# A change to a kernel

A Trainium2 kernel in raw Bass. Each change is traced through the code before it is run; then its result is given, and at the end why.

## The inputs

From the reference program:

~~~python
kernel_name = 'mk_prb_d1_jaxref_r8_3e673c'
~~~

The reference program's inputs, by name, type and shape:

~~~text
L0_attn_x: float32 [8, 512, 128]
L0_attn_ln_g: float32 [128]
L0_attn_ln_b: float32 [128]
L0_attn_combine_w: float32 [128, 256]
L0_attn_combine_b: float32 [128]
L0_attn_f_in_w: float32 [512, 128]
L0_attn_f_conv_w: float32 [256, 4]
L0_attn_f_conv_b: float32 [256]
L0_attn_f_x_w: float32 [40, 256]
L0_attn_f_dt_w: float32 [256, 8]
L0_attn_f_dt_b: float32 [256]
L0_attn_f_A_log: float32 [256, 16]
L0_attn_f_D: float32 [256]
L0_attn_f_out_w: float32 [128, 256]
L0_attn_b_in_w: float32 [512, 128]
L0_attn_b_conv_w: float32 [256, 4]
L0_attn_b_conv_b: float32 [256]
L0_attn_b_x_w: float32 [40, 256]
L0_attn_b_dt_w: float32 [256, 8]
L0_attn_b_dt_b: float32 [256]
L0_attn_b_A_log: float32 [256, 16]
L0_attn_b_D: float32 [256]
L0_attn_b_out_w: float32 [128, 256]
L0_ffn_router_w: float32 [8, 128]
L0_ffn_gate_w: float32 [8, 352, 128]
L0_ffn_up_w: float32 [8, 352, 128]
L0_ffn_down_w: float32 [8, 128, 352]
~~~

## The kernel

This version passes the check below. Parts that the changes do not touch are left out, as marked.

~~~python
import concourse.bass as bass
from concourse import mybir
from contextlib import ExitStack
F32 = mybir.dt.float32
I32 = mybir.dt.int32
U32 = mybir.dt.uint32
ALU = mybir.AluOpType
ACT = mybir.ActivationFunctionType
AX_X = mybir.AxisListType.X
P = 128
NB, L, H = 8, 512, 128
KB = L // P
NBLK = NB * KB
DI, DS, DR, NTAP = 256, 16, 8, 4
NDBC = DR + 2 * DS
G, DD = 4, 32
R = DS // G
J = DI // DD
RH = 2
NSTEP = J * R // RH
UNITS = 2 * NB
E, IF, IFP = 8, 352, 384
NCH = IFP // P
NTILE = NBLK + E - 1
EPS = 1e-5
LAST = UNITS * NSTEP
NP = 3
NA, NH = 3, 10
LEAD = 4
LATE = 2
NW, ND = 2, 2
SILU_SET, EXP_SET = "silu_and_others", "natural_log_exp_and_others"
C_ON_DVE = (LAST - 5, LAST - 3, LAST - 1)
C_ID, C_TRI, C_SEL, C_IOTA, C_THR, C_NOTFIRST, C_TILE = 0, 128, 256, 288, 296, 328, 584
C_SPREAD = C_TILE + NTILE
C_END = C_SPREAD + 4 * P
NCOL = 14
def front_step(v, k):
    return NSTEP * v + k
def fronts(m, k):
    return [v for v in range(1, UNITS) if front_step(v, k) == m]
def turns(m, k):
    return [b for b in range(1, NB) if NSTEP * 2 * b + k == m]
def ln_step(c, part):
    return part - 1 if c == 0 else 2 * (c - 1) + (0, 2, 3, 4, 5)[part]
def norms(m, part):
    return [c for c in range(NB) if ln_step(c, part) == m]
R0 = ln_step(NB - 1, 4) + 1
F0 = R0 + 20
G0 = F0 + 15 * NTILE // 4 + 17
def tiles_at(m, k, more=0):
    return [n for n in range(NTILE + more) if F0 + 15 * n // 4 + k == m]
def gather_step(b):
    return G0 + 5 * b if b >= NB - LATE else max(G0 + 5 * b, NSTEP * (2 * b + 2) + 14)
def gathers(m, k):
    return [b for b in range(NB) if gather_step(b) + k == m]
def out_step(b, k):
    s0 = NSTEP * (2 * b + 1)
    if b < NB - 1:
        return s0 + NSTEP + (12, 12, 13, 13, 12, 14, 15)[k]
    return s0 + (16, 16, 17, NSTEP + 6, 16, NSTEP + 6, NSTEP + 6)[k]
STEPS = max(LAST + 6, out_step(NB - 1, 6) + 1, gather_step(NB - 1) + 9)
def place(s):
    return s // 4, s % 2, (s // 2) % 2
def c_on_pool(m):
    return m + 1 - sum(x <= m for x in C_ON_DVE)
def c_on_dve(m):
    return sum(x <= m for x in C_ON_DVE)
def mamba_moe_kernel(nc, x, in_wT, conv_wT, x_wT, dt_wT, A_log, out_w, comb_wT, comb_b,
                     col_vectors, router_wT, gate_up, down, consts, out):
    ctx = ExitStack()
    with ctx:
        def sb(name, shape, dt=F32):
            return ctx.enter_context(nc.sbuf_tensor(name, shape, dt))
        def sem(name):
            return ctx.enter_context(nc.semaphore(name))
        def sems(name, n):
            return [sem(f"{name}{i}") for i in range(n)]
        def dram(name, shape, dt=F32):
            return nc.dram_tensor(name, shape, dt, kind="Internal").ap()
# ... lines 81 to 86 left out
        def by_batch(t, b):
            return t.rearrange("(b k p) h -> b p k h", b=NB, p=P)[b]
        cst = sb("cst", [P, C_END])
        ones = sb("ones", [P, P])
        neg_half = sb("neg_half", [P, 1])
        w_in = sb("w_in", [P, 2, NTAP + 1, DI])
        w_x = sb("w_x", [P, 2, 2, NDBC])
        w_dt = sb("w_dt", [DR, 2, DI])
        diag_D = sb("diag_D", [P, P])
        w_out = sb("w_out", [P, 2, 2, H])
# ... lines 97 to 104 left out
        rstd = sb("rstd", [P, NB, 2, KB])
        shift = sb("shift", [P, NB, 2, KB])
        xnT = sb("xnT", [P, L])
        xpad = sb("xpad", [P, L + 6])
        xi = sb("xi", [P, 2, 2, L])
        tmpA = sb("tmpA", [P, 2, L])
        tmpB = sb("tmpB", [P, 2, L])
        du = sb("du", [P, 3, L])
        zs = sb("zs", [P, 2, 2, L])
# ... lines 114 to 135 left out
        def bank(name):
            return ctx.enter_context(nc.psum_tensor(name, [P, 512], F32))
        Y, F, M = bank("y"), bank("front"), bank("moe")
        in_b = ctx.enter_context(nc.psum_tensor("in_b", [P, R + 1, L], F32))
# ... lines 140 to 142 left out
        def spread(j):
            return cst[:, C_SPREAD + j % 4 * P:C_SPREAD + (j % 4 + 1) * P]
# ... lines 145 to 150 left out
        def conv_bias(d, h):
            return cols[:, 2 * d + h:2 * d + h + 1]
        def dt_bias(d, h):
            return cols[:, 4 + 2 * d + h:5 + 2 * d + h]
        def scratch(i, n=NBLK * E):
            return gu_w[:, i // 3, :, :].rearrange("p a b -> p (a b)")[:, (i % 3) * 256:(i % 3) * 256 + n]
# ... lines 157 to 172 left out
        pe_wout, pe_xn_turned, pe_logits, pe_x_turned = sem("pe_wout"), sem("pe_xn_turned"), sem("pe_logits"), sem("pe_x_turned")
        pe_in, pe_z, pe_dbc, pe_dt = sem("pe_in"), sem("pe_z"), sem("pe_dbc"), sem("pe_dt")
        pe_first, pe_du, pe_y, pe_out = sem("pe_first"), sem("pe_du"), sem("pe_y"), sem("pe_out")
        pe_route, pe_xs, pe_gate, pe_up, pe_down = sem("pe_route"), sem("pe_xs"), sem("pe_gate"), sem("pe_up"), sem("pe_down")
        act_xnT, act_logits, act_xpad = sem("act_xnT"), sem("act_logits"), sem("act_xpad")
        act_xn, act_xn2 = sem("act_xn"), sem("act_xn2")
        act_xin, act_xi, act_z, act_zs = sem("act_xin"), sem("act_xi"), sem("act_z"), sem("act_zs")
        act_dbc, act_dt = sem("act_dbc"), sem("act_dt")
        act_exp, act_log, act_A, act_decay = sem("act_exp"), sem("act_log"), sem("act_A"), sem("act_decay")
        act_first, act_thf, act_xsT, act_ys = sem("act_first"), sem("act_thf"), sem("act_xsT"), sem("act_ys")
        act_y, act_D, act_up, act_out = sem("act_y"), sem("act_D"), sem("act_up"), sem("act_out")
        dve_const, dve_win, dve_diag, dve_wout = sem("dve_const"), sem("dve_win"), sem("dve_diag"), sem("dve_wout")
        dve_norm, dve_shift = sem("dve_norm"), sem("dve_shift")
        dve_delta, dve_du = sem("dve_delta"), sem("dve_du")
        dve_mult, dve_scan, dve_C, dve_gated = sem("dve_mult"), sem("dve_scan"), sem("dve_C"), sem("dve_gated")
        dve_sum, dve_route = sem("dve_sum"), sem("dve_route")
        dve_late = sem("dve_late")
        pool_zero, pool_rstd, pool_base, pool_fin = sem("pool_zero"), sem("pool_rstd"), sem("pool_base"), sem("pool_fin")
        pool_delta, pool_du, pool_C = sem("pool_delta"), sem("pool_du"), sem("pool_C")
        pool_gated, pool_acted, pool_sum = sem("pool_gated"), sem("pool_acted"), sem("pool_sum")
        pool_late = sem("pool_late")
        N_PREFIX = 6
        N_POS, N_TILE_EXPERT = 19, 22
        def wait_delta(e, v, h):
            if v == 0:
                e.wait_ge(dve_delta, h + 1)
            else:
                e.wait_ge(pool_delta, 2 * (v - 1) + h + 1)
        def wait_du(e, v, h):
            if v == 0:
                e.wait_ge(dve_du, h + 1)
            else:
                e.wait_ge(pool_du, 2 * (v - 1) + h + 1)
        def wait_gated(e, i):
            if i < 2 * UNITS - 1:
                e.wait_ge(pool_gated, i + 1)
            else:
                e.wait_ge(dve_gated, 1)
        def wait_sum(e, b):
            if b < NB - 1:
                e.wait_ge(pool_sum, b + 1)
            else:
                e.wait_ge(dve_sum, 1)
        def du_slot(v, h):
            return 1 + v % 2 if h else 0
        def wait_c(e, m):
            e.wait_ge(pool_C, c_on_pool(m))
            if c_on_dve(m):
                e.wait_ge(dve_C, c_on_dve(m))
        def wait_pair(e, q):
            if q == 0:
                e.wait_ge(act_first, 2)
            else:
                e.wait_ge(in_pair[q % NP], 32 * ((q - 1) // NP + 1 if q % NP else q // NP))
        def sync_program(e):
# ... lines 228 to 239 left out
            def store_norm(c):
                e.wait_ge(act_xn, c + 1)
                e.dma_start(by_batch(xn_d, c), xn[:, :, :]).then_inc(out_xn, 16)
            def store_base(c):
                e.wait_ge(pool_base, c + 1)
                e.dma_start(by_batch(base_d, c), xin[:, c % 2, :, :]).then_inc(out_base[c % 2], 16)
            def load_again(b):
                e.wait_ge(pe_x_turned, b)
                e.dma_start(xn2[:, :, :], by_batch(x, b)).then_inc(in_again, 16)
            def store_dbc(v):
                e.wait_ge(act_dbc, v + 1)
                if v >= 2:
                    e.wait_ge(in_bc[v % 2], 32 * (v // 2))
                e.dma_start(dbc_d[v % 2], dbc[:, :]).then_inc(out_dbc, 16)
            def load_bc(v):
                k = v % 2
                e.wait_ge(out_dbc, 16 * (v + 1))
                if v == 1:
                    e.wait_ge(dve_win, 4)
                if v >= 2:
                    e.wait_ge(dve_mult, NSTEP * (v - 1))
                    wait_c(e, NSTEP * (v - 1) - 1)
                for dst, row in ((B_rep, DR), (C_rep, DR + DS)):
                    e.dma_start(dst[:, k, :, :].rearrange("p r t -> p (r t)"),
                                dbc_d[k, row:row + DS, :].rearrange("(g r) t -> g (r t)", g=G)
                                .unsqueeze(0).broadcast_to([DD, G, R * L])).then_inc(in_bc[k], 16)
            def load_pair(v, p):
                q = 4 * v + p
                wait_delta(e, v, p // 2)
                if q >= NP:
                    e.wait_ge(act_decay, 4 * (q - NP) + 4)
                for j in range(2):
                    c = (2 * p + j) % 4 * DD
                    e.dma_start(delta_rep[:, q % NP, j, :], tmpA[c:c + DD, p // 2, :]
                                .unsqueeze(1).broadcast_to([DD, G, L])).then_inc(in_pair[q % NP], 16)
# ... lines 275 to 279 left out
            def clear_sorted(n):
                w = min(KB, NTILE - n)
                if n == 0:
                    e.wait_ge(pool_zero, 1)
                e.dma_start(flat[:, n:n + w, :],
                            up_f[:, :, :].rearrange("p a c -> p (a c)")[:, 0:w * H].rearrange(
                                "p (n h) -> p n h", h=H)).then_inc(out_clear, 16)
            for m in range(STEPS):
# ... lines 288 to 298 left out
                    store_dbc(v)
                for v in fronts(m, -9):
                    load_bc(v)
                for v in fronts(m, -6):
                    load_pair(v, 0)
                for v in fronts(m, -5):
                    load_pair(v, 1)
                for v in fronts(m, -2):
                    load_pair(v, 2)
                if s == 2 and u < UNITS:
                    load_pair(u, 3)
                for c in norms(m, 1):
                    store_norm(c)
                for c in norms(m, 2):
                    store_base(c)
                if s == NSTEP - 2 and u % 2 == 1:
                    b = u // 2
# ... lines 316 to 322 left out
                        dst = out if b >= NB - LATE else attn_d
                        e.dma_start(by_batch(dst, b), base_in[:, :, :]).then_inc(out_attn, 16)
                for c in range(NB):
                    if R0 + 2 + 2 * c == m:
                        e.wait_ge(out_xn, 16 * (c + 1))
                        if c >= 2:
                            e.wait_ge(out_sort[c % 2], 64 * (c // 2))
# ... lines 330 to 367 left out
            for k in range(2):
                e.wait_ge(out_fin[k], 16 * (NB - LATE) // 2)
        def tensor_program(e):
            def turn_xn(c):
                e.wait_ge(act_xn, c + 1)
                if c == 0:
                    e.wait_ge(act_first, 2)
                else:
                    e.wait_ge(act_logits, c)
                for k in range(KB):
                    i = e.transpose(M[:, k * P:(k + 1) * P], xn[:, k, :], ident)
                i.then_inc(pe_xn_turned, 1)
            def router(c):
                e.wait_ge(act_xnT, c + 1)
                for k in range(KB):
                    i = e.matmul(M[:, k * E:(k + 1) * E], xnT[:, k * P:(k + 1) * P], rw[:, :], start=True, stop=True)
                i.then_inc(pe_logits, 1)
            def turn_x(b):
                e.wait_ge(act_xn2, b + 1)
                if b == 0:
                    e.wait_ge(in_front, 64)
                else:
                    e.wait_ge(act_z, 2 * (2 * b - 1) + 2)
                    if b >= 2:
                        e.wait_ge(act_out, b - 1)
                for k in range(KB):
                    i = e.transpose(F[:, k * P:(k + 1) * P], xn2[:, k, :], ident)
                i.then_inc(pe_x_turned, 1)
            def in_proj(v, h, part):
                b, d = divmod(v, 2)
                if part:
                    pass
                elif h and v:
                    e.wait_ge(act_xin, 2 * v - 1)
                elif d == 0 and h == 0:
                    e.wait_ge(act_xpad, b + 1)
                    if v == 0:
                        e.wait_ge(dve_win, 2)
                elif v:
                    if v == 1:
                        e.wait_ge(dve_win, 4)
                    e.wait_ge(act_z, 2 * (v - 1) + 2)
                for k in range(2 * part, 2 * part + 2):
                    at = k if d == 0 else 2 * (NTAP - 1) - k
                    i = e.matmul((M if v == 0 and h else F)[:, :], w_in[:, d, k, h * P:(h + 1) * P], xpad[:, at:at + L],
                                 start=(k == 0), stop=(k == NTAP - 1))
                if part:
                    i.then_inc(pe_in, 1)
            def z_proj(v, h):
                b, d = divmod(v, 2)
                if h:
                    e.wait_ge(act_z, 2 * v + 1)
                elif v:
                    e.wait_ge(act_dt, 2 * v + 2)
                else:
                    e.wait_ge(act_first, 2)
                e.matmul(F[:, :], w_in[:, d, NTAP, h * P:(h + 1) * P], xpad[:, 3:3 + L],
                         start=True, stop=True).then_inc(pe_z, 1)
            def x_proj(v):
                d = v % 2
                e.wait_ge(act_xi, 2 * v + 2)
                if v == 0:
                    e.wait_ge(in_rest, 112)
                for h in range(2):
                    i = e.matmul(F[0:NDBC, :], w_x[:, d, h, :], xi[:, v % 2, h, :], start=(h == 0), stop=(h == 1))
                i.then_inc(pe_dbc, 1)
            def dt_proj(v, h):
                d = v % 2
                if h and v:
                    e.wait_ge(act_dt, 2 * v + 1)
                else:
                    e.wait_ge(act_dbc, v + 1)
                e.matmul((M if v == 0 and h else F)[:, :], w_dt[:, d, h * P:(h + 1) * P], dbc[0:DR, :], start=True, stop=True).then_inc(pe_dt, 1)
            def spread_du(v, j):
                wait_du(e, v, j // 4)
                if J * v + j >= 2:
                    e.wait_ge(dve_scan, 2 * (J * v + j - 1))
                e.matmul(in_b[:, R * (j % 2), :], spread(j), du[:, du_slot(v, j // 4), :],
                         start=True, stop=True).then_inc(pe_du, 1)
            def first_pair():
                e.wait_ge(in_back, 48)
                wait_delta(e, 0, 0)
                e.wait_ge(act_dt, 2)
                for j in range(2):
                    e.matmul((F, M)[j][:, :], spread(j), tmpA[:, 0, :], start=True, stop=True).then_inc(pe_first, 1)
            def first_skip():
                e.wait_ge(dve_diag, 1)
                e.wait_ge(dve_wout, 1)
                e.matmul(Y[:, :], diag_D[:, :], xi[:, 0, 0, :], start=True, stop=False, skip_group_check=True)
            def sum_states(u, p, rh):
                m = NSTEP * u + 4 * p
                if m and p % 2 == 0 and rh == 0:
                    e.wait_ge(act_D, 2 * u + p // 2)
                wait_c(e, m + 2 + rh)
                for r in range(RH):
                    for w in range(2):
                        c = (2 * p + w) % 4
                        i = e.matmul(Y[c * DD:(c + 1) * DD, :], sel, hs[:, (m + 2 * w + rh) % NH, r * L:(r + 1) * L],
                                     start=False, stop=(rh == 1 and r == RH - 1), skip_group_check=True)
                if rh:
                    i.then_inc(pe_y, 1)
            def bias_mm(b):
                if b < NB - 1:
                    e.wait_ge(act_z, 2 * (2 * b + 3) + 2)
                else:
                    e.wait_ge(act_out, NB - 1)
                if b == 0:
                    e.wait_ge(dve_const, 1)
                e.matmul(F[:, :].rearrange("p (k h) -> p k h", k=KB), ones[0:1, :],
                         comb_bias[:, :].unsqueeze(1).broadcast_to([1, KB, H]),
                         start=True, stop=False, skip_group_check=True)
            def out_mm(b, q):
                wait_gated(e, 4 * b + q)
                for k in range(KB):
                    i = e.matmul(F[:, k * H:(k + 1) * H], yg[:, q // 2, q % 2, k * P:(k + 1) * P],
                                 w_out[:, q // 2, q % 2, :], start=False, stop=(q == 3), skip_group_check=True)
                i.then_inc(pe_out, 1)
# ... lines 485 to 490 left out
            for d in range(2):
                for h in range(2):
                    i = e.matmul(Y[:, (2 * d + h) * H:(2 * d + h + 1) * H], outw_t[:, d, h * P:(h + 1) * P],
                                 combw_t[:, d, :], start=True, stop=True)
            i.then_inc(pe_wout, 1)
            x_proj(0)
            dt_proj(0, 0)
            dt_proj(0, 1)
            first_pair()
            spread_du(0, 0)
            first_skip()
            for m in range(STEPS):
                u, s = divmod(m, NSTEP)
                if m % 2 and m + 1 < LAST:
# ... lines 505 to 528 left out
                if m >= 8 and m - 8 < LAST and (m - 8) % 4 == 0:
                    u2, s2 = divmod(m - 8, NSTEP)
                    sum_states(u2, s2 // 4, 1)
                for c in norms(m, 2):
                    turn_xn(c)
                for c in norms(m, 3):
                    router(c)
                for b in turns(m, -17):
                    turn_x(b)
                if m < 2:
                    z_proj(0, m)
                for v in fronts(m, -15):
                    in_proj(v, 0, 0)
                for v in fronts(m, -14):
                    in_proj(v, 0, 1)
                for v in fronts(m, -13):
                    in_proj(v, 1, 0)
                for v in fronts(m, -12):
                    in_proj(v, 1, 1)
                for v in fronts(m, -11):
                    x_proj(v)
# ... lines 550 to 586 left out
        def scalar_program(e):
# ... lines 588 to 591 left out
            e.dma_start(combw_t, comb_wT).then_inc(in_rest, 16)
            e.dma_start(rw[:, :], router_wT).then_inc(in_rest, 16)
            e.dma_start(comb_bias[:, :], comb_b).then_inc(in_rest, 16)
            def normalize(dst, src, c, i, done):
                for k in range(KB):
                    o = e.activation(dst[:, k, :], src[:, k, :], ACT.Identity, scale=rstd[:, c, i, k:k + 1],
                                     bias=shift[:, c, i, k:k + 1])
                o.then_inc(done, 1)
            def norm_one(c):
                e.wait_ge(dve_shift, min(c, 1) + 1)
                e.wait_ge(in_x[c % 2], 16 * (c // 2 + 1))
                if c:
                    e.wait_ge(out_xn, 16 * c)
                    e.wait_ge(pe_xn_turned, c)
                    e.wait_ge(pool_base, c)
                normalize(xn, xin[:, c % 2, :, :], c, 0, act_xn)
            def norm_two(b):
                e.wait_ge(dve_shift, min(b, 1) + 1)
                if b == 0:
                    e.wait_ge(in_x[0], 16)
                else:
                    e.wait_ge(in_again, 16 * b)
                normalize(xn2, xn2 if b else xin[:, 0, :, :], b, 1, act_xn2)
            def turned_xn(c):
                e.wait_ge(pe_xn_turned, c + 1)
                e.copy(xnT[:, :], M[:, :]).then_inc(act_xnT, 1)
            def keep_logits(c):
                e.wait_ge(pe_logits, c + 1)
                e.copy(logits[:, c * KB:(c + 1) * KB, :].rearrange("p k e -> p (k e)"),
                       M[:, 0:KB * E]).then_inc(act_logits, 1)
            def turned_x(b):
                e.wait_ge(pe_x_turned, b + 1)
                if b == 0:
                    e.wait_ge(dve_const, 4)
                    e.wait_ge(in_front, 64)
                if b:
                    e.wait_ge(pe_z, 2 * (2 * b - 1) + 2)
                e.activation(xpad[:, 3:3 + L], F[:, :], ACT.Identity,
                             scale=cols[:, 12:13], bias=cols[:, 13:14]).then_inc(act_xpad, 1)
            def first_xi(h):
                e.wait_ge(pe_in, h + 1)
                e.activation(xi[:, 0, h, :], (F, M)[h][:, :], ACT.Silu, bias=conv_bias(0, h)).then_inc(act_xi, 1)
            def keep_xi(v, h):
                e.wait_ge(pe_in, 2 * v + h + 1)
                if v >= 2:
                    e.wait_ge(act_D, 2 * (v - 2) + 1)
                    wait_du(e, v - 2, 1)
                e.activation(xi[:, v % 2, h, :], F[:, :], ACT.Identity, bias=conv_bias(v % 2, h)).then_inc(act_xin, 1)
            def keep_z(v, h):
                e.wait_ge(pe_z, 2 * v + h + 1)
                if v >= 2:
                    wait_gated(e, 2 * (v - 2) + h)
                e.copy(zs[:, v % 2, h, :], F[:, :]).then_inc(act_z, 1)
            def silu(v):
                if v < UNITS:
                    e.wait_ge(act_xin, 2 * v)
                    t = xi[:, v % 2, :, :]
                    e.activation(t, t, ACT.Silu).then_inc(act_xi, 2)
                e.wait_ge(act_z, 2 * (v - 1) + 2)
                t = zs[:, (v - 1) % 2, :, :]
                e.activation(t, t, ACT.Silu).then_inc(act_zs, 2)
            def dbc_out(v):
                e.wait_ge(pe_dbc, v + 1)
                if v >= 1:
                    e.wait_ge(out_dbc, 16 * v)
                    e.wait_ge(pe_dt, 2 * v)
                e.copy(dbc[:, :], F[0:NDBC, :]).then_inc(act_dbc, 1)
            def dt_out(v, h):
                e.wait_ge(pe_dt, 2 * v + h + 1)
                if v >= 1:
                    wait_pair(e, 4 * (v - 1) + 2 * h)
                    wait_pair(e, 4 * (v - 1) + 2 * h + 1)
                t = M if v == 0 and h else F
                e.activation(tmpA[:, h, :], t[:, :], ACT.Relu, bias=dt_bias(v % 2, h))
                e.activation(tmpB[:, h, :], t[:, :], ACT.Abs, bias=dt_bias(v % 2, h)).then_inc(act_dt, 1)
            def softplus(v):
                e.wait_ge(act_dt, 2 * v + 2)
                e.activation(tmpB[:, :, :], tmpB[:, :, :], ACT.Exp, scale=-1.0).then_inc(act_exp, 1)
                e.wait_ge(act_exp, v + 1)
                for h in range(2):
                    e.activation(tmpB[:, h, :], tmpB[:, h, :], ACT.Ln, bias=1.0).then_inc(act_log, 1)
            def next_y(i):
                u, h = divmod(i, 2)
                e.wait_ge(pe_y, 2 * i + 2)
                if u >= 2:
                    e.wait_ge(pe_out, i - 3)
                e.copy(yg[:, u % 2, h, :], Y[:, :]).then_inc(act_y, 1)
                u, h = divmod(i + 1, 2)
                e.wait_ge(act_y, i + 1)
                e.wait_ge(act_xi, i + 2)
                e.activation(Y[:, :], xi[:, u % 2, h, :], ACT.Copy,
                             scale=cols[:, 8 + 2 * (u % 2) + h:9 + 2 * (u % 2) + h]).then_inc(act_D, 1)
            def decay(m):
                u, s = divmod(m, NSTEP)
                p, rh, jj = place(s)
                q, d = 4 * u + p, u % 2
                if s % 4 == 0:
                    wait_pair(e, q)
                if m == 0:
                    e.wait_ge(act_A, 2)
                    e.wait_ge(dve_const, 5)
                if m >= 2 * NA and m % 2 == 0:
                    e.wait_ge(dve_scan, m - 2 * NA + 2)
                src = delta_rep[:, q % NP, jj, 1:L] if d == 0 else delta_rep[:, q % NP, jj, 0:L - 1]
                for r in range(RH * rh, RH * rh + RH):
                    i = e.activation(dA[:, m // 2 % NA, r * L + 1:(r + 1) * L], src, ACT.Exp,
                                     scale=A_sb[:, d, 2 * p + jj, r:r + 1])
                i.then_inc(act_decay, 1)
            e.preload_act_table_set(SILU_SET)
            norm_two(0)
            turned_x(0)
            first_xi(0)
# ... lines 704 to 708 left out
            e.mul(A_sb[:, :, :, :], A_sb[:, :, :, :], -1.0).then_inc(act_A, 1)
            dbc_out(0)
            dt_out(0, 0)
            dt_out(0, 1)
            softplus(0)
            for j in range(2):
                e.wait_ge(pe_first, j + 1)
                e.copy(delta_rep[:, 0, j, :], (F, M)[j][:, :]).then_inc(act_first, 1)
            for m in range(LEAD):
                decay(m)
            for m in range(STEPS):
                if m < 2:
                    keep_z(0, m)
                for b in turns(m, -16):
                    turned_x(b)
                for v in fronts(m, -13):
                    keep_xi(v, 0)
                for v in range(1, UNITS + 1):
                    if front_step(v, -11) == m:
                        e.preload_act_table_set(SILU_SET)
                        if v < UNITS:
                            keep_xi(v, 1)
# ... lines 731 to 734 left out
                    dbc_out(v)
                for v in fronts(m, -9):
                    dt_out(v, 0)
                for v in fronts(m, -8):
                    dt_out(v, 1)
                    softplus(v)
                for v in fronts(m, -6):
                    keep_z(v, 0)
                for v in fronts(m, -5):
                    keep_z(v, 1)
                for c in norms(m, 3):
                    turned_xn(c)
                for c in norms(m, 4):
                    keep_logits(c)
                if m % 8 == 5 and 0 <= m // 8 - 1 < 2 * UNITS - 1:
                    next_y(m // 8 - 1)
# ... lines 751 to 771 left out
                if m == F0 + 6:
                    e.wait_ge(pe_xs, 1)
                    e.copy(xsT[:, 0, :], M[:, IFP:IFP + P]).then_inc(act_xsT, 1)
                for n in tiles_at(m, 9):
                    if (m + 11) % NSTEP:
                        e.preload_act_table_set(SILU_SET)
                    e.wait_ge(pe_gate, n + 1)
                    e.wait_ge(pe_xs, min(n + 2, NTILE))
                    if n >= 3:
                        e.wait_ge(pe_down, n - 2)
# ... lines 782 to 788 left out
                    decay(m + LEAD)
                for c in norms(m, 1):
                    norm_one(c)
                for b in turns(m, -18):
                    norm_two(b)
        def vector_program(e):
            def moments_of(first, n, rows, done):
                mom = moments[:, first:first + n, :, :]
                for k in range(n * KB):
                    o = e.bn_stats(stats[:, k, :], rows[:, k, :])
                o.then_inc(dve_norm, 1)
                e.wait_ge(dve_norm, done + 1)
                for k in range(n * KB):
                    o = e.bn_aggr(moments[:, first + k // KB, k % KB, :], stats[:, k, :])
                o.then_inc(dve_norm, 1)
                e.wait_ge(dve_norm, done + 2)
                e.tensor_scalar(rstd[:, first:first + n, 0, :], mom[:, :, :, 1], EPS, None, ALU.add).then_inc(dve_norm, 1)
                e.wait_ge(dve_norm, done + 3)
                e.scalar_tensor_tensor(rstd[:, first:first + n, 1, :], rstd[:, first:first + n, 0, :], EPS,
                                       mom[:, :, :, 1], ALU.mult, ALU.add).then_inc(dve_norm, 1)
            def shifts(first, n):
                e.wait_ge(pool_rstd, min(first, 1) + 1)
                for i in range(2):
                    o = e.scalar_tensor_tensor(shift[:, first:first + n, i, :], rstd[:, first:first + n, i, :], -1.0,
                                               moments[:, first:first + n, :, 0], ALU.mult, ALU.mult)
                o.then_inc(dve_shift, 1)
# ... lines 815 to 845 left out
            def times_C(m):
                u, s = divmod(m, NSTEP)
                p, rh, jj = place(s)
                e.wait_ge(dve_scan, m + 1)
                e.tensor_tensor(hs[:, m % NH, :], hs[:, m % NH, :],
                                C_rep[:, u % 2, RH * rh:RH * rh + RH, :].rearrange("p r t -> p (r t)"),
                                ALU.mult).then_inc(dve_C, 1)
            def last_gate():
                u, h = UNITS - 1, 1
                e.wait_ge(pe_y, 4 * UNITS)
                e.wait_ge(pe_out, 4 * (u // 2))
                e.tensor_tensor(yg[:, u % 2, h, :], Y[:, :], zs[:, u % 2, h, :], ALU.mult).then_inc(dve_gated, 1)
            def last_out():
                e.wait_ge(pe_out, 4 * NB)
                e.wait_ge(dve_late, 1)
                e.tensor_tensor(base_in[:, :, :].rearrange("p k h -> p (k h)"), F[:, :],
                                base_in[:, :, :].rearrange("p k h -> p (k h)"), ALU.add).then_inc(dve_sum, 1)
            def route():
# ... lines 864 to 919 left out
                e.wait_ge(dve_route, 21)
                e.tensor_scalar(ej_i[:, :], tmp[:, 0:NTILE], float(E - 1), None, ALU.min).then_inc(dve_route, 1)
            e.memset(ones[:, :], 1.0).then_inc(dve_const, 1)
            e.memset(neg_half[:, :], -0.5).then_inc(dve_const, 1)
            e.memset(xpad[:, 0:NTAP - 1], 0.0).then_inc(dve_const, 1)
            e.memset(xpad[:, L + NTAP - 1:], 0.0).then_inc(dve_const, 1)
            e.memset(dA[:, :, 0:R * L + 1:L], 0.0).then_inc(dve_const, 1)
            e.wait_ge(in_x[0], 16)
            moments_of(0, 1, xin[:, 0, :, :], 0)
            shifts(0, 1)
            def fold_conv(d):
                e.tensor_tensor(w_in[:, d, 0:NTAP, :],
                                inw_t[:, d, 0:DI].unsqueeze(1).broadcast_to([P, NTAP, DI]),
                                cwb[:, d, :, :], ALU.mult).then_inc(dve_win, 1)
                e.tensor_copy(w_in[:, d, NTAP, :], inw_t[:, d, DI:2 * DI]).then_inc(dve_win, 1)
# ... lines 935 to 938 left out
            fold_conv(1)
            e.wait_ge(in_all_x, 16)
            moments_of(1, NB - 1, x_rest, 4)
            e.wait_ge(pe_wout, 1)
            e.tensor_copy(w_out[:, :, :, :].rearrange("p d h o -> p (d h o)"), Y[:, :]).then_inc(dve_wout, 1)
            shifts(1, NB - 1)
            for h in range(2):
                e.wait_ge(act_log, h + 1)
                e.tensor_tensor(tmpA[:, h, :], tmpA[:, h, :], tmpB[:, h, :], ALU.add).then_inc(dve_delta, 1)
                e.wait_ge(dve_delta, h + 1)
                e.wait_ge(act_xi, h + 1)
                e.tensor_tensor(du[:, du_slot(0, h), :], tmpA[:, h, :], xi[:, 0, h, :], ALU.mult).then_inc(dve_du, 1)
            for m in range(STEPS):
                u, s = divmod(m, NSTEP)
                if m == LAST + 1:
                    b = NB - 1
                    e.wait_ge(in_gather[b % 2], 64 * (b // 2 + 1))
                    e.wait_ge(in_base, 16 * (b + 1))
# ... lines 957 to 972 left out
                    if m % 2 and x in (m - 1, m):
                        times_C(x)
        def gpsimd_program(e):
            def inverse_root(first, n):
                e.wait_ge(dve_norm, 4 * min(first, 1) + 4)
                if first == 0:
                    e.wait_ge(dve_const, 2)
                r = rstd[:, first:first + n, :, :].rearrange("p c i k -> p (c i k)")
                e.tensor_tensor(r, r, neg_half[:, :].broadcast_to([P, n * 2 * KB]), ALU.pow).then_inc(pool_rstd, 1)
            def add_base(c):
                e.wait_ge(act_xn, c + 1)
                if c == 0:
                    e.wait_ge(act_xn2, 1)
                e.tensor_tensor(xin[:, c % 2, :, :], xin[:, c % 2, :, :], xn[:, :, :], ALU.add).then_inc(pool_base, 1)
            inverse_root(0, 1)
            e.memset(up_f[:, :, :], 0.0).then_inc(pool_zero, 1)
            inverse_root(1, NB - 1)
            for m in range(STEPS):
                u, s = divmod(m, NSTEP)
                for c in norms(m, 1):
                    add_base(c)
                for h in range(2):
                    for v in fronts(m, -7 + h):
                        e.wait_ge(act_log, 2 * v + h + 1)
                        e.tensor_tensor(tmpA[:, h, :], tmpA[:, h, :], tmpB[:, h, :], ALU.add).then_inc(pool_delta, 1)
                        e.wait_ge(pool_delta, 2 * (v - 1) + h + 1)
                        e.wait_ge(act_xi, 2 * v + h + 1)
# ... lines 1000 to 1024 left out
                        e.tensor_tensor(t, t, xnT[:, :], ALU.add).then_inc(pool_sum, 1)
                for c in range(NB):
                    for k in range(KB):
                        if R0 + 3 + 2 * c + k // 2 == m:
                            if k == 0:
                                e.wait_ge(in_sort[c % 2], 16 * (c // 2 + 1))
                            if c == 0 and k == 0:
# ... lines 1032 to 1072 left out
def shape_constants():
# ... lines 1074 to 1080 left out
    c[:, C_NOTFIRST:C_NOTFIRST + E * NBLK] = np.tile(np.arange(NBLK) > 0, E)
# ... lines 1082 to 1084 left out
def kernel(**inputs):
# ... lines 1086 to 1089 left out
    def both(name, lay):
        return np.ascontiguousarray(np.stack([lay(a[f"L0_attn_{d}_{name}"]) for d in "fb"]))
    def halves(v):
        return v.reshape(2, P).T
# ... lines 1094 to 1119 left out
    for name, v in arrays.items():
        v = np.ascontiguousarray(v)
        fed["in_" + name] = v
        args.append(nc.dram_tensor("in_" + name, v.shape, mybir.dt.from_np(v.dtype), kind="ExternalInput").ap())
    out = nc.dram_tensor("out_0", (NBLK * P, H), F32, kind="ExternalOutput").ap()
# ... lines 1125 to 1128 left out
~~~

## The check

Each version is built for the chip and then run in the instruction-level simulator with its race detector on. The run must end, and the outputs must be finite and agree with the reference within bounds. A version can fail by a data race, a semaphore race, a deadlock, NaN or inf, wrong values, a read of memory that it has not written, or a refusal by the build. The simulator fills memory that was never written with NaN and refuses most reads of bytes that still belong to an earlier tile.

## Change 1, to the kernel above

~~~diff
--- before.py
+++ after.py
@@ -42,22 +42,22 @@
 def turns(m, k):
     return [b for b in range(1, NB) if NSTEP * 2 * b + k == m]
 def ln_step(c, part):
-    return part - 1 if c == 0 else 2 * (c - 1) + (0, 2, 3, 4, 5)[part]
+    return 3 * c + (-3, 0, 1, 2, 3, 4, 5)[part]
 def norms(m, part):
     return [c for c in range(NB) if ln_step(c, part) == m]
-R0 = ln_step(NB - 1, 4) + 1
-F0 = R0 + 20
+R0 = ln_step(NB - 1, 6) + 1
+F0 = R0 + 17
 G0 = F0 + 15 * NTILE // 4 + 17
 def tiles_at(m, k, more=0):
     return [n for n in range(NTILE + more) if F0 + 15 * n // 4 + k == m]
 def gather_step(b):
-    return G0 + 5 * b if b >= NB - LATE else max(G0 + 5 * b, NSTEP * (2 * b + 2) + 14)
+    return G0 + 5 * b - 1 if b >= NB - LATE else max(G0 + 5 * b, NSTEP * (2 * b + 2) + 14)
 def gathers(m, k):
     return [b for b in range(NB) if gather_step(b) + k == m]
 def out_step(b, k):
     s0 = NSTEP * (2 * b + 1)
     if b < NB - 1:
-        return s0 + NSTEP + (12, 12, 13, 13, 12, 14, 15)[k]
+        return s0 + NSTEP + (11, 11, 12, 12, 11, 13, 14)[k]
     return s0 + (16, 16, 17, NSTEP + 6, 16, NSTEP + 6, NSTEP + 6)[k]
 STEPS = max(LAST + 6, out_step(NB - 1, 6) + 1, gather_step(NB - 1) + 9)
 def place(s):
@@ -88,7 +88,6 @@
             return t.rearrange("(b k p) h -> b p k h", b=NB, p=P)[b]
         cst = sb("cst", [P, C_END])
         ones = sb("ones", [P, P])
-        neg_half = sb("neg_half", [P, 1])
         w_in = sb("w_in", [P, 2, NTAP + 1, DI])
         w_x = sb("w_x", [P, 2, 2, NDBC])
         w_dt = sb("w_dt", [DR, 2, DI])
@@ -175,7 +174,7 @@
         pe_first, pe_du, pe_y, pe_out = sem("pe_first"), sem("pe_du"), sem("pe_y"), sem("pe_out")
         pe_route, pe_xs, pe_gate, pe_up, pe_down = sem("pe_route"), sem("pe_xs"), sem("pe_gate"), sem("pe_up"), sem("pe_down")
         act_xnT, act_logits, act_xpad = sem("act_xnT"), sem("act_logits"), sem("act_xpad")
-        act_xn, act_xn2 = sem("act_xn"), sem("act_xn2")
+        act_rstd, act_xn, act_xn2 = sem("act_rstd"), sem("act_xn"), sem("act_xn2")
         act_xin, act_xi, act_z, act_zs = sem("act_xin"), sem("act_xi"), sem("act_z"), sem("act_zs")
         act_dbc, act_dt = sem("act_dbc"), sem("act_dt")
         act_exp, act_log, act_A, act_decay = sem("act_exp"), sem("act_log"), sem("act_A"), sem("act_decay")
@@ -187,7 +186,7 @@
         dve_mult, dve_scan, dve_C, dve_gated = sem("dve_mult"), sem("dve_scan"), sem("dve_C"), sem("dve_gated")
         dve_sum, dve_route = sem("dve_sum"), sem("dve_route")
         dve_late = sem("dve_late")
-        pool_zero, pool_rstd, pool_base, pool_fin = sem("pool_zero"), sem("pool_rstd"), sem("pool_base"), sem("pool_fin")
+        pool_zero, pool_base, pool_fin = sem("pool_zero"), sem("pool_base"), sem("pool_fin")
         pool_delta, pool_du, pool_C = sem("pool_delta"), sem("pool_du"), sem("pool_C")
         pool_gated, pool_acted, pool_sum = sem("pool_gated"), sem("pool_acted"), sem("pool_sum")
         pool_late = sem("pool_late")
@@ -299,17 +298,17 @@
                     store_dbc(v)
                 for v in fronts(m, -9):
                     load_bc(v)
+                for v in fronts(m, -7):
+                    load_pair(v, 0)
                 for v in fronts(m, -6):
-                    load_pair(v, 0)
-                for v in fronts(m, -5):
                     load_pair(v, 1)
                 for v in fronts(m, -2):
                     load_pair(v, 2)
                 if s == 2 and u < UNITS:
                     load_pair(u, 3)
-                for c in norms(m, 1):
+                for c in norms(m, 2):
                     store_norm(c)
-                for c in norms(m, 2):
+                for c in norms(m, 3):
                     store_base(c)
                 if s == NSTEP - 2 and u % 2 == 1:
                     b = u // 2
@@ -323,7 +322,7 @@
                         dst = out if b >= NB - LATE else attn_d
                         e.dma_start(by_batch(dst, b), base_in[:, :, :]).then_inc(out_attn, 16)
                 for c in range(NB):
-                    if R0 + 2 + 2 * c == m:
+                    if R0 + 2 + 3 * c // 2 == m:
                         e.wait_ge(out_xn, 16 * (c + 1))
                         if c >= 2:
                             e.wait_ge(out_sort[c % 2], 64 * (c // 2))
@@ -371,7 +370,7 @@
             def turn_xn(c):
                 e.wait_ge(act_xn, c + 1)
                 if c == 0:
-                    e.wait_ge(act_first, 2)
+                    e.wait_ge(act_z, 2)
                 else:
                     e.wait_ge(act_logits, c)
                 for k in range(KB):
@@ -415,13 +414,13 @@
                     i.then_inc(pe_in, 1)
             def z_proj(v, h):
                 b, d = divmod(v, 2)
-                if h:
+                if v == 0:
+                    e.wait_ge(act_first, h + 1)
+                elif h:
                     e.wait_ge(act_z, 2 * v + 1)
-                elif v:
+                else:
                     e.wait_ge(act_dt, 2 * v + 2)
-                else:
-                    e.wait_ge(act_first, 2)
-                e.matmul(F[:, :], w_in[:, d, NTAP, h * P:(h + 1) * P], xpad[:, 3:3 + L],
+                e.matmul((M if v == 0 and h else F)[:, :], w_in[:, d, NTAP, h * P:(h + 1) * P], xpad[:, 3:3 + L],
                          start=True, stop=True).then_inc(pe_z, 1)
             def x_proj(v):
                 d = v % 2
@@ -444,12 +443,11 @@
                     e.wait_ge(dve_scan, 2 * (J * v + j - 1))
                 e.matmul(in_b[:, R * (j % 2), :], spread(j), du[:, du_slot(v, j // 4), :],
                          start=True, stop=True).then_inc(pe_du, 1)
-            def first_pair():
+            def first_pair(j):
                 e.wait_ge(in_back, 48)
                 wait_delta(e, 0, 0)
-                e.wait_ge(act_dt, 2)
-                for j in range(2):
-                    e.matmul((F, M)[j][:, :], spread(j), tmpA[:, 0, :], start=True, stop=True).then_inc(pe_first, 1)
+                e.wait_ge(act_dt, j + 1)
+                e.matmul((F, M)[j][:, :], spread(j), tmpA[:, 0, :], start=True, stop=True).then_inc(pe_first, 1)
             def first_skip():
                 e.wait_ge(dve_diag, 1)
                 e.wait_ge(dve_wout, 1)
@@ -496,8 +494,9 @@
             x_proj(0)
             dt_proj(0, 0)
             dt_proj(0, 1)
-            first_pair()
+            first_pair(0)
             spread_du(0, 0)
+            first_pair(1)
             first_skip()
             for m in range(STEPS):
                 u, s = divmod(m, NSTEP)
@@ -529,21 +528,25 @@
                 if m >= 8 and m - 8 < LAST and (m - 8) % 4 == 0:
                     u2, s2 = divmod(m - 8, NSTEP)
                     sum_states(u2, s2 // 4, 1)
-                for c in norms(m, 2):
+                for c in norms(m, 3):
                     turn_xn(c)
-                for c in norms(m, 3):
+                for c in norms(m, 5):
                     router(c)
-                for b in turns(m, -17):
+                for b in turns(m, -18):
                     turn_x(b)
-                if m < 2:
-                    z_proj(0, m)
+                if m == 0:
+                    z_proj(0, 0)
+                    z_proj(0, 1)
+                for v in fronts(m, -16):
+                    if v > 1:
+                        in_proj(v, 0, 0)
                 for v in fronts(m, -15):
-                    in_proj(v, 0, 0)
+                    if v == 1:
+                        in_proj(v, 0, 0)
+                    in_proj(v, 0, 1)
                 for v in fronts(m, -14):
-                    in_proj(v, 0, 1)
+                    in_proj(v, 1, 0)
                 for v in fronts(m, -13):
-                    in_proj(v, 1, 0)
-                for v in fronts(m, -12):
                     in_proj(v, 1, 1)
                 for v in fronts(m, -11):
                     x_proj(v)
@@ -592,6 +595,12 @@
             e.dma_start(combw_t, comb_wT).then_inc(in_rest, 16)
             e.dma_start(rw[:, :], router_wT).then_inc(in_rest, 16)
             e.dma_start(comb_bias[:, :], comb_b).then_inc(in_rest, 16)
+            def inverse_root(first, n):
+                e.wait_ge(dve_norm, 4 * min(first, 1) + 4)
+                r = rstd[:, first:first + n, :, :].rearrange("p c i k -> p (c i k)")
+                e.activation(r, r, ACT.Ln).then_inc(act_rstd, 1)
+                e.wait_ge(act_rstd, 2 * min(first, 1) + 1)
+                e.activation(r, r, ACT.Exp, scale=-0.5).then_inc(act_rstd, 1)
             def normalize(dst, src, c, i, done):
                 for k in range(KB):
                     o = e.activation(dst[:, k, :], src[:, k, :], ACT.Identity, scale=rstd[:, c, i, k:k + 1],
@@ -622,7 +631,7 @@
             def turned_x(b):
                 e.wait_ge(pe_x_turned, b + 1)
                 if b == 0:
-                    e.wait_ge(dve_const, 4)
+                    e.wait_ge(dve_const, 3)
                     e.wait_ge(in_front, 64)
                 if b:
                     e.wait_ge(pe_z, 2 * (2 * b - 1) + 2)
@@ -641,7 +650,7 @@
                 e.wait_ge(pe_z, 2 * v + h + 1)
                 if v >= 2:
                     wait_gated(e, 2 * (v - 2) + h)
-                e.copy(zs[:, v % 2, h, :], F[:, :]).then_inc(act_z, 1)
+                e.copy(zs[:, v % 2, h, :], (M if v == 0 and h else F)[:, :]).then_inc(act_z, 1)
             def silu(v):
                 if v < UNITS:
                     e.wait_ge(act_xin, 2 * v)
@@ -664,12 +673,11 @@
                 t = M if v == 0 and h else F
                 e.activation(tmpA[:, h, :], t[:, :], ACT.Relu, bias=dt_bias(v % 2, h))
                 e.activation(tmpB[:, h, :], t[:, :], ACT.Abs, bias=dt_bias(v % 2, h)).then_inc(act_dt, 1)
-            def softplus(v):
-                e.wait_ge(act_dt, 2 * v + 2)
-                e.activation(tmpB[:, :, :], tmpB[:, :, :], ACT.Exp, scale=-1.0).then_inc(act_exp, 1)
-                e.wait_ge(act_exp, v + 1)
-                for h in range(2):
-                    e.activation(tmpB[:, h, :], tmpB[:, h, :], ACT.Ln, bias=1.0).then_inc(act_log, 1)
+            def softplus(v, h):
+                e.wait_ge(act_dt, 2 * v + h + 1)
+                e.activation(tmpB[:, h, :], tmpB[:, h, :], ACT.Exp, scale=-1.0).then_inc(act_exp, 1)
+                e.wait_ge(act_exp, 2 * v + h + 1)
+                e.activation(tmpB[:, h, :], tmpB[:, h, :], ACT.Ln, bias=1.0).then_inc(act_log, 1)
             def next_y(i):
                 u, h = divmod(i, 2)
                 e.wait_ge(pe_y, 2 * i + 2)
@@ -685,11 +693,13 @@
                 u, s = divmod(m, NSTEP)
                 p, rh, jj = place(s)
                 q, d = 4 * u + p, u % 2
-                if s % 4 == 0:
+                if q == 0:
+                    e.wait_ge(act_first, jj + 1)
+                elif s % 4 == 0:
                     wait_pair(e, q)
                 if m == 0:
                     e.wait_ge(act_A, 2)
-                    e.wait_ge(dve_const, 5)
+                    e.wait_ge(dve_const, 4)
                 if m >= 2 * NA and m % 2 == 0:
                     e.wait_ge(dve_scan, m - 2 * NA + 2)
                 src = delta_rep[:, q % NP, jj, 1:L] if d == 0 else delta_rep[:, q % NP, jj, 0:L - 1]
@@ -697,6 +707,8 @@
                     i = e.activation(dA[:, m // 2 % NA, r * L + 1:(r + 1) * L], src, ACT.Exp,
                                      scale=A_sb[:, d, 2 * p + jj, r:r + 1])
                 i.then_inc(act_decay, 1)
+            e.preload_act_table_set(EXP_SET)
+            inverse_root(0, 1)
             e.preload_act_table_set(SILU_SET)
             norm_two(0)
             turned_x(0)
@@ -709,22 +721,28 @@
             e.mul(A_sb[:, :, :, :], A_sb[:, :, :, :], -1.0).then_inc(act_A, 1)
             dbc_out(0)
             dt_out(0, 0)
+            softplus(0, 0)
             dt_out(0, 1)
-            softplus(0)
             for j in range(2):
                 e.wait_ge(pe_first, j + 1)
                 e.copy(delta_rep[:, 0, j, :], (F, M)[j][:, :]).then_inc(act_first, 1)
-            for m in range(LEAD):
+                if j == 0:
+                    for m in range(2):
+                        decay(m)
+                    softplus(0, 1)
+            for m in range(2, LEAD):
                 decay(m)
+            inverse_root(1, NB - 1)
             for m in range(STEPS):
-                if m < 2:
-                    keep_z(0, m)
-                for b in turns(m, -16):
+                if m == 0:
+                    keep_z(0, 0)
+                    keep_z(0, 1)
+                for b in turns(m, -17):
                     turned_x(b)
-                for v in fronts(m, -13):
+                for v in fronts(m, -14):
                     keep_xi(v, 0)
                 for v in range(1, UNITS + 1):
-                    if front_step(v, -11) == m:
+                    if front_step(v, -12) == m:
                         e.preload_act_table_set(SILU_SET)
                         if v < UNITS:
                             keep_xi(v, 1)
@@ -735,16 +753,17 @@
                     dbc_out(v)
                 for v in fronts(m, -9):
                     dt_out(v, 0)
+                    softplus(v, 0)
                 for v in fronts(m, -8):
                     dt_out(v, 1)
-                    softplus(v)
+                    softplus(v, 1)
                 for v in fronts(m, -6):
                     keep_z(v, 0)
                 for v in fronts(m, -5):
                     keep_z(v, 1)
-                for c in norms(m, 3):
+                for c in norms(m, 4):
                     turned_xn(c)
-                for c in norms(m, 4):
+                for c in norms(m, 6):
                     keep_logits(c)
                 if m % 8 == 5 and 0 <= m // 8 - 1 < 2 * UNITS - 1:
                     next_y(m // 8 - 1)
@@ -773,7 +792,7 @@
                     e.wait_ge(pe_xs, 1)
                     e.copy(xsT[:, 0, :], M[:, IFP:IFP + P]).then_inc(act_xsT, 1)
                 for n in tiles_at(m, 9):
-                    if (m + 11) % NSTEP:
+                    if (m + 12) % NSTEP:
                         e.preload_act_table_set(SILU_SET)
                     e.wait_ge(pe_gate, n + 1)
                     e.wait_ge(pe_xs, min(n + 2, NTILE))
@@ -789,7 +808,7 @@
                     decay(m + LEAD)
                 for c in norms(m, 1):
                     norm_one(c)
-                for b in turns(m, -18):
+                for b in turns(m, -19):
                     norm_two(b)
         def vector_program(e):
             def moments_of(first, n, rows, done):
@@ -807,7 +826,7 @@
                 e.scalar_tensor_tensor(rstd[:, first:first + n, 1, :], rstd[:, first:first + n, 0, :], EPS,
                                        mom[:, :, :, 1], ALU.mult, ALU.add).then_inc(dve_norm, 1)
             def shifts(first, n):
-                e.wait_ge(pool_rstd, min(first, 1) + 1)
+                e.wait_ge(act_rstd, 2 * min(first, 1) + 2)
                 for i in range(2):
                     o = e.scalar_tensor_tensor(shift[:, first:first + n, i, :], rstd[:, first:first + n, i, :], -1.0,
                                                moments[:, first:first + n, :, 0], ALU.mult, ALU.mult)
@@ -920,7 +939,6 @@
                 e.wait_ge(dve_route, 21)
                 e.tensor_scalar(ej_i[:, :], tmp[:, 0:NTILE], float(E - 1), None, ALU.min).then_inc(dve_route, 1)
             e.memset(ones[:, :], 1.0).then_inc(dve_const, 1)
-            e.memset(neg_half[:, :], -0.5).then_inc(dve_const, 1)
             e.memset(xpad[:, 0:NTAP - 1], 0.0).then_inc(dve_const, 1)
             e.memset(xpad[:, L + NTAP - 1:], 0.0).then_inc(dve_const, 1)
             e.memset(dA[:, :, 0:R * L + 1:L], 0.0).then_inc(dve_const, 1)
@@ -939,17 +957,20 @@
             fold_conv(1)
             e.wait_ge(in_all_x, 16)
             moments_of(1, NB - 1, x_rest, 4)
-            e.wait_ge(pe_wout, 1)
-            e.tensor_copy(w_out[:, :, :, :].rearrange("p d h o -> p (d h o)"), Y[:, :]).then_inc(dve_wout, 1)
-            shifts(1, NB - 1)
-            for h in range(2):
+            def delta_du(h):
                 e.wait_ge(act_log, h + 1)
                 e.tensor_tensor(tmpA[:, h, :], tmpA[:, h, :], tmpB[:, h, :], ALU.add).then_inc(dve_delta, 1)
                 e.wait_ge(dve_delta, h + 1)
                 e.wait_ge(act_xi, h + 1)
                 e.tensor_tensor(du[:, du_slot(0, h), :], tmpA[:, h, :], xi[:, 0, h, :], ALU.mult).then_inc(dve_du, 1)
+            delta_du(0)
+            e.wait_ge(pe_wout, 1)
+            e.tensor_copy(w_out[:, :, :, :].rearrange("p d h o -> p (d h o)"), Y[:, :]).then_inc(dve_wout, 1)
             for m in range(STEPS):
                 u, s = divmod(m, NSTEP)
+                if m == 2:
+                    delta_du(1)
+                    shifts(1, NB - 1)
                 if m == LAST + 1:
                     b = NB - 1
                     e.wait_ge(in_gather[b % 2], 64 * (b // 2 + 1))
@@ -973,26 +994,18 @@
                     if m % 2 and x in (m - 1, m):
                         times_C(x)
         def gpsimd_program(e):
-            def inverse_root(first, n):
-                e.wait_ge(dve_norm, 4 * min(first, 1) + 4)
-                if first == 0:
-                    e.wait_ge(dve_const, 2)
-                r = rstd[:, first:first + n, :, :].rearrange("p c i k -> p (c i k)")
-                e.tensor_tensor(r, r, neg_half[:, :].broadcast_to([P, n * 2 * KB]), ALU.pow).then_inc(pool_rstd, 1)
             def add_base(c):
                 e.wait_ge(act_xn, c + 1)
                 if c == 0:
                     e.wait_ge(act_xn2, 1)
                 e.tensor_tensor(xin[:, c % 2, :, :], xin[:, c % 2, :, :], xn[:, :, :], ALU.add).then_inc(pool_base, 1)
-            inverse_root(0, 1)
             e.memset(up_f[:, :, :], 0.0).then_inc(pool_zero, 1)
-            inverse_root(1, NB - 1)
             for m in range(STEPS):
                 u, s = divmod(m, NSTEP)
-                for c in norms(m, 1):
+                for c in norms(m, 2):
                     add_base(c)
                 for h in range(2):
-                    for v in fronts(m, -7 + h):
+                    for v in fronts(m, -8 + h):
                         e.wait_ge(act_log, 2 * v + h + 1)
                         e.tensor_tensor(tmpA[:, h, :], tmpA[:, h, :], tmpB[:, h, :], ALU.add).then_inc(pool_delta, 1)
                         e.wait_ge(pool_delta, 2 * (v - 1) + h + 1)
@@ -1025,7 +1038,7 @@
                         e.tensor_tensor(t, t, xnT[:, :], ALU.add).then_inc(pool_sum, 1)
                 for c in range(NB):
                     for k in range(KB):
-                        if R0 + 3 + 2 * c + k // 2 == m:
+                        if R0 + 3 + (3 * c + k) // 2 == m:
                             if k == 0:
                                 e.wait_ge(in_sort[c % 2], 16 * (c // 2 + 1))
                             if c == 0 and k == 0:
~~~

### Trace

1. The diff in order.
 - `ln_step`, `R0`, `F0`, `gather_step`, `out_step`: new step numbers for norm, sort, tile, gather and output work.
 - `neg_half` and `pool_rstd` go, `act_rstd` comes.
 - sync: pairs 0 and 1 one step earlier, store parts renumbered, sort loads at `3 * c // 2`.
 - tensor: `turn_xn` waits `act_z`; z of half 1 of v=0 goes to M; `first_pair` is split; turns and in_proj earlier.
 - scalar: inverse root by Ln/Exp; `dve_const` waits 3 and 4; z from M; `softplus` per half; `decay` waits `act_first` for q=0; prologue reordered; fronts earlier.
 - vector: `shifts` waits `act_rstd`; one memset goes; `delta_du(1)` and `shifts(1, NB - 1)` move to m=2.
 - gpsimd: inverse root goes; add_base, delta and sort steps move.

2. Step numbers. Parts 0..6 of c fall at 3c-3, 3c, 3c+1, 3c+2, 3c+3, 3c+4, 3c+5. R0 goes from 18 to 27 and F0 from 38 to 44. With NTILE=39, 15*39//4=146, so G0=207. Batch 5 gathers at 232, batch 6 at 236, batch 7 at 241. STEPS = max(262, 263, 250) = 263, so no listed phase is cut off.

3. Norm chain at c=0: norm_one at 0, add_base and store_norm at 1, turn_xn and store_base at 2, turned_xn at 3, router at 4, keep_logits at 5. norm_one(1) at scalar step 3 waits `out_xn` 16, `pe_xn_turned` 1 and `pool_base` 1, all issued by step 2. turn_xn(1) at tensor step 5 waits `act_logits` 1 from scalar step 5, which needs router(0) at tensor step 4. No cycle. The last, c=7, has keep_logits at 26, before R0=27. The next turn rewrites M only after `act_logits`, and the next turned_xn rewrites xnT only after a turn that itself follows router(c) on the tensor queue.

4. Inverse root. Ln raises `act_rstd` to 1, the Exp waits 1 and makes 2; `shifts(0,1)` waits 2. For the rest the Exp waits 2*1+1=3 and makes 4; the second shift waits 4. Inputs are variance+EPS and EPS*(var+EPS)+var, positive for varying rows. exp(-0.5 ln r) is the reciprocal root that the pow gave. Is Ln in the loaded set? `EXP_SET` is "natural_log_exp_and_others", which the Trainium skill (ScalarE: Activation LUTs) says holds both exp and ln. The prologue loads it first, and SILU_SET follows before the first Silu. The second root runs right after decays, in EXP_SET. Normalize reads rstd after `dve_shift`, which follows the Exp's own increment, so its scale operand is not stale.

5. `dve_const` now counts ones 1, xpad head 2, xpad tail 3, dA 4. `turned_x` waits 3, decay(0) waits 4, bias_mm waits 1: each matches. Printed waits on `pool_rstd` are both replaced.

6. Prologue as a possible cycle.
 - Tensor: dt_proj(0,0) to F, dt_proj(0,1) to M, first_pair(0) to F on `act_dt` 1 and `dve_delta` 1, spread_du(0,0) on `dve_du` 1, first_pair(1) to M on `act_dt` 2, first_skip on `dve_wout` 1.
 - Scalar: dt_out(0,0), softplus(0,0) raises `act_log` 1, dt_out(0,1) raises `act_dt` 2, copy of F, decays 0 and 1, softplus(0,1), copy of M, decays 2 and 3, inverse_root(1,7).
 - Vector: moments to `dve_norm` 8, delta_du(0) on `act_log` 1, then the w_out copy on `pe_wout` 1, signalled before x_proj(0).
 Every wait points backwards. `place(0)`, `place(1)` have jj=0 and `place(2)`, `place(3)` have jj=1, so `act_first` jj+1 names the right copy.

7. Banks at m=0. z_proj(0,0) overwrites F after `act_first` 1, z_proj(0,1) overwrites M after `act_first` 2. keep_z reads F and then M under `pe_z` 1 and 2. turn_xn(0) takes M after `act_z` 2; in_proj(1,0,0), held at m=1, takes F after `act_z` 2. No two engines share a bank unordered.

8. Late `delta_du(1)`. Vector steps 0 and 1 work on j=0, needing only du of half 0. The first user of half 1 is spread j=4, around tensor step 7, under `dve_du` 2. Can dt_out(1,1) overwrite tmpA half 1 before du(1) reads it? Pairs 2 and 3 prove only `dve_delta` 2. The spread for j=4 waits `dve_du` 2, and dt_out(1,1) at scalar step 8 waits `pe_dt` 4. The lines placing dt_proj and the spread are omitted; the odd-step header `if m % 2 and m + 1 < LAST` heads the step. If dt_proj(1,1) follows that spread, this closes. Earlier spreads also need scans: j=3 waits `dve_scan` 4, and scans 2 and 3 of the vector queue come after the m=2 block where scans keep step with m. The FIFO queue then puts du(1) ahead of them.

9. Front v, middle trip v=4. Turn for b=2 at 46, turned_x at 47, in_proj at 48, 49, 50, 51, keep_xi at 50 and 52, silu at 52, x_proj at 53. keep_xi(4,0) waits `act_D` 5: next_y(4) is at m=45. turn_x(2) waits `act_z` 8, from keep_z(3,1) at 43, and `act_out` 1. Output of batch 0 runs at 43 to 46, one earlier as the turn is. bias_mm(0) waits keep_z(3,1), also step 43; z_proj's step is omitted, but keep_z(v,0) at -6 and the chained `act_z` wait fit a z_proj ahead of it.

10. softplus halves: `act_exp` 2v+h+1 and `act_log` 2v+h+1 each gain one per half. Pool adds half 0 at 16v-8 after scalar 16v-9, half 1 at 16v-7 after 16v-8. load_pair(v,0) at 16v-7 waits `pool_delta` 2v-1 and `act_decay` 16v-8; that decay was issued at scalar step 16v-13. Pair 1 needs 16v-4, issued at 16v-9.

11. Table skip: `(m + 12) % NSTEP` is zero exactly where front -12 loaded SILU_SET earlier in the step. Tile steps run 53 to 195; each such m from 68 upward has v at most 16, so a load exists. The return to EXP_SET is omitted.

12. Sort: c=3 loads at R0+6 and waits the scatters of c=1, whose k=3 is at pool step R0+6. Pool reaches it needing only c=1's earlier load, and c=2's load was at R0+5. c=7 ends at R0+15, two before F0, the same gap as before (R0+18 against R0+20).

13. Gather of batch 6 was at 231 against output steps 236 to 239. It is now 236 against 235 to 238. Does pool or sync wait for `in_gather` before issuing that gather? The late add of batch 6 is in omitted lines. A wait at offset 0 or 4 (step 235) on the issuing queue would hang; one at 237 would not. Printed lines show no such wait, and batch 7's use at 257 follows 241. This stays open.

14. Weighing. No printed line gives a fault. The riskiest new access is the late read of tmpA half 1 by delta_du(1), closed by `wait_du` in the spread ahead of `pe_dt`; the main residual risk is a hang at the batch-6 gather. The forecast is that the version passes.

Verdict before the run: it passes the check (chance of passing: 77 in 100).

### Result

The version passed the check. It also gave the right result on a Trainium2 chip.

## Why change 1 passed

A near version deadlocked:

~~~text
DeadlockException: Deadlock detected!
simulate(): machine quiescent with 13 timeline(s) still parked — deadlock:
  Core 0: ACT waits for an instruction of its own.
  Core 0: ACT is stuck at I-4460 (EventSemaphore, just before kernel.py:705): act_first (Sem170) is 1 and must be >= 2. ACT I-4470 (TensorCopy, kernel.py:726) would add 1, but comes 7 instructions after this wait, on the same engine.
  Core 0: PL is stuck at I-7780 (EventSemaphore, just before kernel.py:1075): dve_scan (Sem187) is 0 and must be >= 1. DVE I-6808 (TensorScalarPtr, kernel.py:859) would add 2, but comes 1 instruction after I-6807, where DVE is stuck; 128 more instructions would add to it.
[cut]
~~~

From that version to this one:

~~~diff
--- before.py
+++ after.py
@@ -694,5 +694,7 @@
                 p, rh, jj = place(s)
                 q, d = 4 * u + p, u % 2
-                if s % 4 == 0:
+                if q == 0:
+                    e.wait_ge(act_first, jj + 1)
+                elif s % 4 == 0:
                     wait_pair(e, q)
                 if m == 0:
~~~

The easiest place to break is the scalar prologue. The first `delta_rep` copy raises `act_first` to 1, then `decay(0)` and `decay(1)` run, then `softplus(0, 1)`, and only then does the second copy raise it to 2. `wait_pair` with q=0 demands `act_first` 2. The line that keeps this legal is `if q == 0: e.wait_ge(act_first, jj + 1)`. `place(0)` and `place(1)` give jj=0, so those decays wait for 1. `place(2)` and `place(3)` give jj=1, and they run after the second copy.

The near version still had `if s % 4 == 0: wait_pair(e, q)`. Its message shows ACT at I-4460 with `act_first` at 1, needing 2, and the increment at I-4470, 7 instructions later on the same engine. A wait for a count that only an increment behind it in its own queue can reach can never end. That rule follows from the code's order and is stated by the message. The Pool wait on `dve_scan` is likely downstream, since the scans need the decays.

In the kernel before the change both copies preceded every decay, so the wait for 2 was safe. The chip run of this version was right; the near version on a chip is not run.

The trace in hindsight. Step 6 decided it: it lists the copies and decays in order and matches `act_first` jj+1 to each copy. Step 14 still named the late `tmpA` read as the riskiest access, not this wait.

False: step 5, "Printed waits on `pool_rstd` are both replaced". One such wait is printed, in `shifts`, which is called twice.

Steps 8, 9, 11 and 13 rested partly on left-out lines: the places of dt_proj, the spread and z_proj, the return to EXP_SET, and the batch-6 gather. The pass shows no hang at that gather and no race reported on `tmpA` half 1; the right chip result agrees for that run.

To carry over. When a prologue is split so that consumers run between two increments of one semaphore on the same engine, check that each consumer waits only for the count already issued ahead of it in that queue.
